# A change to a kernel

A Trainium2 kernel in raw Bass. Each change is traced through the code before it is run; then its result is given, and at the end why.

## The inputs

From the reference program:

~~~python
kernel_name = 'mk_vit_tower_d4_tok_img256_r4_88068c'
~~~

The reference program's inputs, by name, type and shape:

~~~text
x: float32 [128, 64, 64, 1]
L0_tok_p_w: float32 [32, 3]
L0_tok_p_b: float32 [32]
L0_tok_fw: float32 [4, 2, 32, 32, 12, 12, 2]
L0_tok_w1_w: float32 [4, 32, 32]
L0_tok_w1_b: float32 [4, 32]
L0_tok_w2_w: float32 [4, 32, 32]
L0_tok_w2_b: float32 [4, 32]
L0_tok_q1_w: float32 [4, 32]
L0_tok_q1_b: float32 [4]
L0_tok_q2_w: float32 [1, 4]
L0_tok_q2_b: float32 [1]
L0_attn_q_weight: float32 [64, 64]
L0_ffn_gate_w: float32 [64, 8]
L0_ffn_gate_b: float32 [8]
L0_ffn_w1: float32 [8, 64, 256]
L0_ffn_b1: float32 [8, 256]
L0_ffn_w2: float32 [8, 256, 64]
L0_ffn_b2: float32 [8, 64]
L1_attn_wqv_w: float32 [1536, 64]
L1_attn_wqv_b: float32 [1536]
L1_attn_wk: float32 [8, 64]
L1_attn_fanin_w: float32 [64, 64]
L1_attn_fanin_b: float32 [64]
L1_ffn_router_w: float32 [8, 64]
L1_ffn_w1: float32 [8, 64, 64]
L1_ffn_b1: float32 [8, 64]
L1_ffn_w2: float32 [8, 64, 64]
L1_ffn_b2: float32 [8, 64]
L2_attn_Wqkv: float32 [192, 64]
L2_attn_ln1_g: float32 [64]
L2_attn_ln1_b: float32 [64]
L2_attn_W1: float32 [64, 64]
L2_attn_b1: float32 [64]
L2_attn_W2: float32 [64, 64]
L2_attn_b2: float32 [64]
L2_attn_ln2_g: float32 [64]
L2_attn_ln2_b: float32 [64]
L2_ffn_Wr: float32 [64, 8]
L2_ffn_br: float32 [8]
L2_ffn_W1: float32 [8, 64, 128]
L2_ffn_b1: float32 [8, 128]
L2_ffn_W2: float32 [8, 128, 64]
L2_ffn_b2: float32 [8, 64]
L2_ffn_gamma: float32 [64]
L2_ffn_beta: float32 [64]
L3_attn_w_norm1: float32 [64]
L3_attn_w_qkv: float32 [64, 192]
L3_attn_w_out: float32 [64, 64]
L3_attn_b_out: float32 [64]
L3_attn_w_norm2: float32 [64]
L3_ffn_W_gat: float32 [64, 16]
L3_ffn_att_src: float32 [4, 4]
L3_ffn_att_dst: float32 [4, 4]
L3_ffn_b_gat: float32 [16]
L3_ffn_ln_gamma: float32 [16]
L3_ffn_ln_beta: float32 [16]
L3_ffn_W1: float32 [4, 64, 128]
L3_ffn_b1: float32 [4, 128]
L3_ffn_W2: float32 [4, 128, 64]
L3_ffn_b2: float32 [4, 64]
L3_ffn_edge_index: int32 [2, 262144]
~~~

## The kernel

This version passes the check below. Parts that the changes do not touch are left out, as marked.

~~~python
import itertools
import numpy as np
from contextlib import ExitStack, contextmanager
import concourse.bass as bass
from concourse import mybir
F32 = mybir.dt.float32
I32 = mybir.dt.int32
BF16 = mybir.dt.bfloat16
F16 = mybir.dt.float16
ALU = mybir.AluOpType
ACT = mybir.ActivationFunctionType
AX = mybir.AxisListType.X
P = 128
# ... lines 14 to 31 left out
        self.ident, self.ones, self.upto, self.before, self.iota = c["ident"], c["ones"], c["upto"], c["before"], c["iota"]
# ... lines 33 to 118 left out
    sp = np.zeros((4, KQ, KYG, KX, 2, GI))
# ... lines 120 to 842 left out
def pick_first_of(c, v, t, val, key, pick, tmp, e):
# ... lines 844 to 846 left out
    c.link(v.tensor_tensor(pick, val, bc(key, e), ALU.is_equal))
    c.link(v.tensor_tensor(pick, pick, order, ALU.mult))
    c.link(v.tensor_reduce(tmp, pick, AX, ALU.max))
    c.link(v.tensor_tensor(pick, pick, bc(tmp, e), ALU.is_equal))
# ... lines 851 to 1012 left out
def experts(t, name, make_gate, E, F, act_fn, w1, b1, w2, b2, pick, base, finish, gain=None, shift=None, beside=None, late=None):
# ... lines 1014 to 1019 left out
    with ExitStack() as ctx:
# ... lines 1021 to 1038 left out
        with t.stage(*names, *gate_sems, "f_loaded", "row_placed", "row_out", "pool_first0", "pool_first1") as (block, own, centred, squared, var_ready, std_ready, x_ready, xt_turned, xt_moved, l_done, each_ready,
# ... lines 1040 to 1063 left out
            def _(pe):
# ... lines 1065 to 1093 left out
                def spreads(p):
# ... lines 1095 to 1097 left out
                    if shared == 1:
                        for j in range(2):
# ... lines 1100 to 1102 left out
                            pe.matmul(g_bank[j][:, :], pick[half, 2 * v + j, :], gate_t[half, g % 2, :], start=True, stop=True).then_inc(g_spread, 1)
                    else:
                        if p >= 2:
                            pe.wait_ge(gated, 2 * (p - 1))
                        pe.matmul(g_bank[p % 2][:, :], pick[0:4 * E, v, :], gate_t[0:4 * E, g % 2, :], start=True, stop=True).then_inc(g_spread, 1)
# ... lines 1108 to 2176 left out
NODES = NB * S
EDGES = 262144
LISTED = EDGES + NODES
COLS = LISTED // P
RUN = 64
CHUNKS_E = LISTED // (P * RUN)
ROWS = LISTED // RUN
HD, EX = 4, 4
# ... lines 2185 to 2187 left out
PICKS = 7
TURNED = PICKS * PICK_COLS
ASKED = RUN - TURNED
# ... lines 2191 to 2348 left out
def graph_table(t, d, start, wg, att_src, att_dst, el, keep, flag, far, first, begin, tab):
    nc = t.nc
    CK = TILES // IT
    BANKS = -(-CHUNKS_E // 4)
    with ExitStack() as ctx:
# ... lines 2354 to 2357 left out
        bits = sb("bits", [P, CHUNKS_E, TURNED], I32)
        near = sb("near", [P, CHUNKS_E, TURNED])
        near_t = sb("near_t", [TURNED, CHUNKS_E * P], F16)
# ... lines 2361 to 2366 left out
        with t.stage(*names) as (block, asked, where_in, starts_kept, loaded, own, near_ready, near_turned, near_moved, near_kept, centred, squared, var_ready, std_ready,
# ... lines 2368 to 2385 left out
            def _(pe):
                def turn_near(b):
                    if b >= 2:
                        pe.wait_ge(near_moved, b - 1)
                    for c in range(4 * b, min(4 * b + 4, CHUNKS_E)):
# ... lines 2391 to 2415 left out
            def _(act):
                def move_near(b):
                    width = (min(4 * b + 4, CHUNKS_E) - 4 * b) * P
# ... lines 2419 to 2435 left out
            def _(v):
# ... lines 2437 to 2440 left out
                    c.link(v.tensor_tensor(prod[:], wg, a[0:D], ALU.mult))
                    c.link(v.tensor_reduce(tab_w[:, 16 + HD * n:16 + HD * (n + 1)], prod[:].rearrange("p (h e) -> p h e", e=EX), AX, ALU.add))
                v.wait_ge(loaded, 32)
                sources = el[:, 1:COLS + 1, 0].rearrange("p (c j) -> p c j", j=RUN)[:, :, ASKED:RUN]
                c.link(v.tensor_scalar(bits[:], sources, NEAR * P - 1, None, ALU.bitwise_and))
                v.tensor_copy(near[:], bits[:]).then_inc(near_ready, 1)
                v.wait_ge(near_ready, 1)
                def norm(i):
                    hi, xi = t.h[:, i * IT:(i + 1) * IT, :], x[:, i % 2]
                    c.link(v.tensor_reduce(mean, hi, AX, ALU.add))
                    c.link(v.tensor_scalar(mean, mean, -1.0 / D, None, ALU.mult))
                    if i >= 2:
                        v.wait_ge(xt_turned, G * (i - 1))
                    v.tensor_tensor(xi, hi, bc(mean, D), ALU.add).then_inc(centred, 1)
                    v.wait_ge(squared, i + 1)
                    c.link(v.tensor_reduce(var, t.n_tmp[:], AX, ALU.add))
                    v.tensor_scalar(var, var, 1.0 / D, 1e-5, ALU.mult, ALU.add).then_inc(var_ready, 1)
                    v.wait_ge(std_ready, i + 1)
                    c.link(v.reciprocal(mean, var))
                    v.tensor_tensor(xi, xi, bc(mean, D), ALU.mult).then_inc(x_ready, 1)
                    v.wait_ge(x_ready, i + 1)
                for i in range(CK):
                    norm(i)
                    if i == 0:
                        c.link(v.tensor_copy(nodef[:], el[:, :, 1]))
                        c.link(v.tensor_scalar(begin[:], nodef[:, 1:2], float(NODES - 1), None, ALU.min))
                        c.link(v.tensor_copy(first[:], begin[:]))
                    if i == 1:
                        c.link(v.tensor_tensor(keep[:], nodef[:, 1:COLS + 1], nodef[:, 0:COLS], ALU.is_equal))
                        c.link(v.tensor_scalar(flag[:], keep[:], -1.0, 1.0, ALU.mult, ALU.add))
                    if i == 2:
                        c.link(v.tensor_scalar(bits[:], sources, 9, None, ALU.logical_shift_right))
                        c.link(v.tensor_copy(far[:], bits[:]))
def graph_attention(t, d, start, wg, att_src, att_dst, b_gat, gamma, beta, scores):
    nc = t.nc
    NEG = -1e30
    with ExitStack() as outer:
        tail3 = t.sb("g_tail3", [P, 3, 20], ctx=outer)
        sb = lambda name, shape, dt=F32: t.sb("g_" + name, shape, dt, ctx=outer)
        el = sb("el", [P, COLS + 1, 2], I32)
        keep = sb("keep", [P, COLS])
        flag = sb("flag", [P, COLS])
        far = sb("far", [P, CHUNKS_E, TURNED])
        first = sb("first", [P, 1], I32)
        begin = sb("begin", [P, 1])
        tab = sb("tab", [P, TILES, TB])
        graph_table(t, d, start, wg, att_src, att_dst, el, keep, flag, far, first, begin, tab)
        with ExitStack() as ctx:
            GB, LR, HB, LEAD = 3, 6, 3, 2
            TURNS = CHUNKS_E * PICKS
            WIDE = PICK_COLS * P
            sb = lambda name, shape, dt=F32: t.sb("g_" + name, shape, dt, ctx=ctx)
            g = sb("g", [P, GB, RUN, TB])
            g0 = sb("g0", [P, TB])
            fence = sb("fence", [P, RUN])
            own_score = sb("own_score", [P, 2, HD, RUN])
            e = sb("e", [P, HD, RUN])
            a = sb("a", [P, HD, RUN])
            m = sb("m", [P, 2, HD, RUN + 1])
            r = sb("r", [P, HD, RUN])
            vals = sb("vals", [P, HD, EX, RUN])
            st = sb("st", [P, 2, RUN, HD, EX + 2])
            near = sb("near", [P, LR, WIDE], F16)
            hot = sb("hot", [P, HB, NEAR, WIDE], BF16)
            apart = sb("apart", [P, 2, WIDE], F16)
            parts = sb("parts", [P, NEAR, 3, HD * EX, FAR], BF16)
            left = sb("left", [P, NEAR, FAR, HD * EX])
            mask = sb("mask", [P, TURNED, FAR])
            prod = sb("prod", [P, PICK_COLS, HD * EX, FAR])
            part = sb("part", [P, TURNED, HD * EX])
            names = ["own", "em", "ee_ready", "st_ready", "even_kept", "odd_kept", "hot_near", "hot_far", "apart_done", "picked_out", "chosen", "table_split", "pool_first0", "pool_row0", "pool_row1", "pool_row2"]
            names += [f"near_in{n}" for n in range(LR)]
            with t.stage(*names) as (block, own, em, ee_ready, st_ready, even_sent, odd_sent, hot_v, hot_a, apart_done, picked, chosen, table_split, first_in, *rest):
                gathered, near_in = rest[0:GB], rest[GB:]
                state_sent = (even_sent, odd_sent)
                @block.sync
                def _(sp):
                    def near_to(lo, hi):
                        for n in range(lo, hi):
                            if n >= LR:
                                sp.wait_ge(hot_v, n - LR + 1)
                                sp.wait_ge(hot_a, n - LR + 1)
                            sp.dma_start(near[:, n % LR, :], d["near"][n * WIDE:(n + 1) * WIDE].unsqueeze(0).broadcast_to([P, WIDE])).then_inc(near_in[n % LR], 16)
                    ahead = lambda c: min(PICKS * (c + 1) + LR - 1, TURNS)
                    near_to(0, ahead(-1))
                    for c in range(CHUNKS_E):
                        near_to(ahead(c - 1), ahead(c))
                        sp.wait_ge(st_ready, c + 1)
                        sp.dma_start(d["states"].rearrange("(p c j) f -> c p (j f)", p=P, j=RUN)[c], st[:, c % 2].rearrange("p j h f -> p (j h f)")).then_inc(state_sent[c % 2], 16)
                    for k in range(2):
                        sp.wait_ge(state_sent[k], 16 * len(range(k, CHUNKS_E, 2)))
                @block.gpsimd
                def _(p):
                    p.indirect_dma_start(out=g0[:], out_offset=None, in_=d["table"], in_offset=bass.IndirectOffsetOnAxis(ap=first[:, 0:1], axis=0)).then_inc(first_in, 16)
                    for c in range(CHUNKS_E):
                        if c >= GB:
                            p.wait_ge(st_ready, c - GB + 1)
                        for j in range(ASKED):
                            at = c * RUN + j + 1
                            p.indirect_dma_start(out=g[:, c % GB, j, :], out_offset=None, in_=d["table"], in_offset=bass.IndirectOffsetOnAxis(ap=el[:, at, 0:1], axis=0)).then_inc(gathered[c % GB], 16)
                    p.wait_ge(first_in, 16)
                    for k in range(GB):
                        p.wait_ge(gathered[k], 16 * ASKED * len(range(k, CHUNKS_E, GB)))
                @block.tensor
                def _(pe):
                    pe.wait_ge(table_split, 1)
                    for n in range(TURNS):
                        pe.wait_ge(hot_v, n + 1)
                        pe.wait_ge(hot_a, n + 1)
                        if n >= 4:
                            pe.wait_ge(chosen, n - 3)
                        for j in range(PICK_COLS):
                            out = t.bank[n % 4 * 2 + j // 2][:, j % 2 * 256:j % 2 * 256 + 256]
                            for k in range(NEAR):
                                for s in range(3):
                                    last = pe.matmul(out, hot[:, n % HB, k, j * P:(j + 1) * P], parts[:, k, s].rearrange("p f i -> p (f i)"), start=(k == 0 and s == 0), stop=(k == NEAR - 1 and s == 2))
                        last.then_inc(picked, 1)
                @block.scalar
                def _(act):
                    def hot_far(n):
                        act.wait_ge(near_in[n % LR], 16 * (n // LR + 1))
                        if n >= HB:
                            act.wait_ge(picked, n - HB + 1)
                        if n >= 1:
                            act.wait_ge(hot_a, n)
                        for k in range(2):
                            last = act.activation(apart[:, k], near[:, n % LR, :], ACT.Abs, bias=t.place[:, NEAR + 2 + k:NEAR + 3 + k])
                        last.then_inc(apart_done, 1)
                        act.wait_ge(apart_done, n + 1)
                        for k in range(2):
                            last = act.activation(hot[:, n % HB, 2 + k, :], apart[:, k], ACT.Relu, scale=-1.0, bias=1.0)
                        last.then_inc(hot_a, 1)
                    for n in range(LEAD):
                        hot_far(n)
                    for c in range(-1, CHUNKS_E):
                        if c >= 0:
                            act.wait_ge(em, c + 1)
                            act.activation(r[:], r[:], ACT.Exp).then_inc(ee_ready, 1)
                            act.activation(e[:], e[:], ACT.Exp).then_inc(ee_ready, 1)
                        for n in range(PICKS * (c + 1) + LEAD, min(PICKS * (c + 2) + LEAD, TURNS)):
                            hot_far(n)
                @block.vector
                def _(v):
                    q = Chain(v, own)
                    iota_far = t.iota[:, 0:FAR].unsqueeze(1).broadcast_to([P, TURNED, FAR])
                    def hot_near(n):
                        if n < TURNS:
                            v.wait_ge(near_in[n % LR], 16 * (n // LR + 1))
                            if n >= HB:
                                v.wait_ge(picked, n - HB + 1)
                            for k in range(2):
                                last = v.tensor_scalar(hot[:, n % HB, k, :], near[:, n % LR, :], t.place[:, k:k + 1], None, ALU.is_equal)
                            last.then_inc(hot_v, 1)
                    def mask_of(c):
                        q.link(v.tensor_tensor(mask[:], bc(far[:, c, :], FAR), iota_far, ALU.is_equal))
                    def choose(c, i):
                        n = PICKS * c + i
                        hot_near(n + LEAD)
                        v.wait_ge(picked, n + 1)
                        for b in range(2):
                            j = 2 * b
                            got = t.bank[n % 4 * 2 + b][:, :].rearrange("p (j f i) -> p j f i", j=2, f=HD * EX)
                            of = mask[:, PICK_COLS * i + j:PICK_COLS * i + j + 2, :].unsqueeze(2).broadcast_to([P, 2, HD * EX, FAR])
                            last = v.tensor_tensor(prod[:, j:j + 2], got, of, ALU.mult)
                        last.then_inc(chosen, 1)
                        v.wait_ge(chosen, n + 1)
                        at = ASKED + PICK_COLS * i
                        q.link(v.tensor_reduce(g[:, c % GB, at:at + PICK_COLS, 0:HD * EX], prod[:], AX, ALU.add))
                    def own_scores(c):
                        gp = g[:, c % GB, ASKED:RUN, :]
                        for k, w in enumerate((att_src, att_dst)):
                            q.link(v.tensor_tensor(part[:], gp[:, :, 0:HD * EX], w.unsqueeze(1).broadcast_to([P, TURNED, HD * EX]), ALU.mult))
                            q.link(v.tensor_reduce(gp[:, :, 16 + HD * k:16 + HD * (k + 1)], part[:].rearrange("p j (h e) -> p j h e", e=EX), AX, ALU.add))
                    t3 = tail3[:].rearrange("p a (h f) -> p a h f", f=EX + 1)
                    by_near = tab[:].rearrange("p (i n) f -> p n i f", n=NEAR)
                    for s in range(3):
                        for k in range(NEAR):
                            part_of = parts[:, k, s].rearrange("p f i -> p i f")
                            whole = by_near[:, k, :, 0:HD * EX] if s == 0 else left[:, k]
                            last = v.tensor_copy(part_of, whole)
                        q.link(last)
                        if s < 2:
                            for k in range(NEAR):
                                part_of = parts[:, k, s].rearrange("p f i -> p i f")
                                whole = by_near[:, k, :, 0:HD * EX] if s == 0 else left[:, k]
                                last = v.tensor_tensor(left[:, k], whole, part_of, ALU.subtract)
                            q.link(last)
                    v.sem_inc(table_split, 1)
                    for n in range(LEAD):
                        hot_near(n)
                    mask_of(0)
                    for i in range(PICKS):
                        choose(0, i)
                    own_scores(0)
                    for c in range(CHUNKS_E):
                        k, was = c % 2, 1 - c % 2
# ... lines 2637 to 2642 stand in the diff
                        v.wait_ge(gathered[c % GB], 16 * ASKED * (c // GB + 1))
                        q.link(v.tensor_tensor(a[:], gn[:, :, 20:24].rearrange("p j h -> p h j"), each(flag), ALU.mult))
                        for h in range(HD):
                            before = g0[:, 20 + h:21 + h] if c == 0 else own_score[:, was, h, RUN - 1:RUN]
                            last = v.tensor_tensor_scan(own_k[:, h, :], keep[:, now], a[:, h, :], before, ALU.mult, ALU.add)
# ... lines 2648 to 2653 stand in the diff
                        q.link(last)
                        q.link(v.tensor_copy(mk[:, :, 0:1], mk[:, :, 1:2] if c == 0 else m[:, was, :, RUN:RUN + 1]))
# ... lines 2656 to 2673 stand in the diff
                                last = v.tensor_tensor_scan(sk[:, :, h, f], r[:, h, :], new, before, ALU.mult, ALU.add)
# ... lines 2675 to 2683 stand in the diff
                    q.link(v.tensor_reduce(begin[:], flag[:], AX, ALU.max))
                    q.link(v.tensor_copy(tail3[:, 2, :], begin[:].broadcast_to([P, 20])))
        with ExitStack() as ctx:
            sb = lambda name, shape, dt=F32: t.sb("k_" + name, shape, dt, ctx=ctx)
            HALF = NODES // 2
            line = sb("line", [20, 3, P])
            mm = sb("mm", [20, P + 1])
            ww = sb("ww", [20, P])
            back = sb("back", [20, 2, P + 1])
            co = sb("co", [P, ST + 1])
            low = sb("low", [P, 3])
            x0 = sb("x0", [P, HALF], I32)
            x1 = sb("x1", [P, HALF], I32)
            pick = sb("pick", [P, NODES])
            end = sb("end", [P, TILES], I32)
            rowf = sb("rowf", [P, TILES])
            se = sb("se", [P, TILES, HD, EX + 2])
            sc_all = sb("sc", [P, TILES, ST + 1])
            mx = sb("mx", [P, TILES, HD])
            wa = sb("wa", [P, TILES, HD])
            wb = sb("wb", [P, TILES, HD])
            agg = sb("agg", [P, TILES, HD, EX])
            tmp = sb("tmp", [P, TILES, HD, EX])
            s1 = sb("s1", [P, TILES])
            s2 = sb("s2", [P, TILES])
            sc = sc_all[:, :, 0:ST].rearrange("p k (h f) -> p k h f", f=EX + 2)
            carry4 = co[:, 0:ST].rearrange("p (h f) -> p h f", f=EX + 2)
            with t.stage("f_loaded", "own", "staged", "pool_gathered", "turned", "add_done", "ex_done", "r_ready", "turn_done", "picked", "x_ready", "a_ready", "s_done", "s_moved", "diffs", "exped", "var_ready", "std_ready") as \
                    (block, loaded, own, staged, gathered, line_turned, row_diffs, row_exped, back_ready, back_turned, picked, floated, co_ready, sc_done, sc_moved, diffs, exped, var_ready, std_ready):
                @block.sync
                def _(sp):
                    for half in range(2):
                        if half:
                            sp.wait_ge(picked, 1)
                        for dst, off in ((x0, 0), (x1, 1)):
                            lo = half * HALF + off
                            sp.dma_start(dst[:], d["starts"][lo:lo + HALF].unsqueeze(0).broadcast_to([P, HALF])).then_inc(loaded, 16)
                    sp.wait_ge(loaded, 64)
                @block.gpsimd
                def _(p):
                    p.wait_ge(staged, 1)
                    for k in range(TILES):
                        p.indirect_dma_start(out=se[:, k].rearrange("p h f -> p (h f)"), out_offset=None, in_=d["states"], in_offset=bass.IndirectOffsetOnAxis(ap=end[:, k:k + 1], axis=0)).then_inc(gathered, 16)
                    p.wait_ge(gathered, 16 * TILES)
                @block.tensor
                def _(pe):
                    for k in range(3):
                        last = pe.transpose(t.bank[0][0:20, k * P:(k + 1) * P], tail3[:, k, :], t.ident[:, :])
                    last.then_inc(line_turned, 1)
                    pe.wait_ge(back_ready, 1)
                    for k in range(2):
                        last = pe.transpose(t.bank[1][:, k * 20:(k + 1) * 20], back[:, k, 0:P], t.ident[0:20, 0:20])
                    last.then_inc(back_turned, 1)
                    pe.wait_ge(co_ready, 1)
                    for b in range(4):
                        if b % 2 == 0:
                            pe.wait_ge(picked, b // 2 + 1)
                        for j in range(16):
                            k = b * 16 + j
                            last = pe.matmul(t.bank[2 + b][:, j * (ST + 1):(j + 1) * (ST + 1)], pick[:, k * P:(k + 1) * P], co[:], start=True, stop=True)
                        last.then_inc(sc_done, 1)
                @block.scalar
                def _(act):
                    act.wait_ge(row_diffs, 1)
                    act.activation(ww[:], ww[:], ACT.Exp).then_inc(row_exped, 1)
                    act.activation(line[:, 1, :], line[:, 1, :], ACT.Exp).then_inc(row_exped, 1)
                    for half in range(2):
                        act.wait_ge(loaded, 32 * (half + 1))
                        for x in (x0, x1):
                            act.activation(x[:].bitcast(F32), x[:], ACT.Copy).then_inc(floated, 1)
                    for b in range(4):
                        act.wait_ge(sc_done, b + 1)
                        act.activation(sc_all[:, 16 * b:16 * b + 16, :].rearrange("p k f -> p (k f)"), t.bank[2 + b][:, 0:16 * (ST + 1)], ACT.Copy).then_inc(sc_moved, 1)
                    act.wait_ge(diffs, 1)
                    act.activation(wa[:], wa[:], ACT.Exp).then_inc(exped, 1)
                    act.activation(wb[:], wb[:], ACT.Exp).then_inc(exped, 1)
                    act.wait_ge(var_ready, 1)
                    act.activation(s2[:], s2[:], ACT.Sqrt).then_inc(std_ready, 1)
                @block.vector
                def _(v):
# ... lines 2764 to 2792 left out
                    for half in range(2):
                        v.wait_ge(floated, 2 * (half + 1))
                        part = pick[:, half * HALF:(half + 1) * HALF]
# ... lines 2796 to 2873 left out
def tower_layout(inp):
# ... lines 2875 to 2887 left out
    for k, v in (("pick", one), ("pick_pairs", two), ("pick_four", one[0:4, 0:4])):
# ... lines 2889 to 2939 left out
def vit_tower(nc, const, fno_in, weights, edges, out):
    with ExitStack() as ctx:
# ... lines 2942 to 2947 left out
        for name, shape, dt in (("listed", [P, COLS, 2], I32), ("sorted1", [LISTED, 2], I32), ("sorted2", [LISTED + 1, 2], I32),
                                ("place1", [LISTED], I32), ("place2", [LISTED, 1], I32), ("starts", [NODES + 1], I32),
                                ("table", [NODES, TB], F32), ("states", [LISTED, ST], F32), ("carries", [ROWS + 1, ST], F32),
                                ("near", [CHUNKS_E * TURNED * P], F16)):
# ... lines 2952 to 2968 left out
        with ExitStack() as sending:
            by_row = Scatter(t, sending, "by_row", ranks.pos, ranks.by_column, d["sorted2"])
            experts(t, "e0", lambda ctx: TopOneGate(t, ctx, w["e0_gate"][:], w["e0_gate_b"][:]), 8, 256, ACT.Relu, w["e0_w1"], w["e0_b1"], w["e0_w2"], w["e0_b2"], w["pick"], None, "guard",
# ... lines 2972 to 2977 left out
            experts(t, "e2", lambda ctx: ImageGate(t, ctx, w["e2_gate"][:]), 8, 128, ACT.Gelu, w["e2_w1"], w["e2_b1"], w["e2_w2"], w["e2_b2"], w["pick"], "own", "norm", w["e2_gamma"][:], w["e2_beta"][:],
# ... lines 2979 to 3009 left out
~~~

## The check

Each version is built for the chip and then run in the instruction-level simulator with its race detector on. The run must end, and the outputs must be finite and agree with the reference within bounds. A version can fail by a data race, a semaphore race, a deadlock, NaN or inf, wrong values, a read of memory that it has not written, or a refusal by the build. The simulator fills memory that was never written with NaN and refuses most reads of bytes that still belong to an earlier tile.

## Change 1, to the kernel above

~~~diff
--- before.py
+++ after.py
@@ -2637,6 +2637,11 @@
                         now = slice(c * RUN, (c + 1) * RUN)
                         gn, mk, sk, own_k = g[:, c % GB], m[:, k], st[:, k], own_score[:, k]
                         each = lambda x: x[:, now].unsqueeze(1).broadcast_to([P, HD, RUN])
+                        def pick(i):
+                            if c + 1 < CHUNKS_E:
+                                choose(c + 1, i)
+                        if c + 1 < CHUNKS_E:
+                            mask_of(c + 1)
                         q.link(v.tensor_scalar(fence[:], flag[:, now], NEG, None, ALU.mult))
                         if c == 0:
                             v.wait_ge(first_in, 16)
@@ -2648,6 +2653,7 @@
                         q.link(last)
                         q.link(v.tensor_tensor(e[:], own_k, gn[:, :, 16:20].rearrange("p j h -> p h j"), ALU.add))
                         q.link(v.scalar_tensor_tensor(e[:], e[:], 0.2, e[:], ALU.mult, ALU.max))
+                        pick(0)
                         for h in range(HD):
                             before = NEG if c == 0 else m[:, was, h, RUN:RUN + 1]
                             last = v.tensor_tensor_scan(mk[:, h, 1:RUN + 1], fence[:], e[:, h, :], before, ALU.add, ALU.max)
@@ -2656,18 +2662,19 @@
                         q.link(v.tensor_tensor(r[:], mk[:, :, 0:RUN], mk[:, :, 1:RUN + 1], ALU.subtract))
                         q.link(v.tensor_tensor(r[:], r[:], each(keep), ALU.mult))
                         v.tensor_tensor(e[:], e[:], mk[:, :, 1:RUN + 1], ALU.subtract).then_inc(em, 1)
-                        if c + 1 < CHUNKS_E:
-                            mask_of(c + 1)
-                            choose(c + 1, 0)
+                        pick(1)
                         v.wait_ge(ee_ready, 2 * c + 2)
                         q.link(v.tensor_tensor(r[:], r[:], each(keep), ALU.mult))
                         for h in range(HD):
                             last = v.tensor_tensor(vals[:, h], gn[:, :, h * EX:(h + 1) * EX].rearrange("p j f -> p f j"),
                                                    e[:, h, :].unsqueeze(1).broadcast_to([P, EX, RUN]), ALU.mult)
                         q.link(last)
+                        pick(2)
                         if c >= 2:
                             v.wait_ge(state_sent[k], 16 * (c // 2))
                         for h in range(HD):
+                            if h >= 1:
+                                pick(2 + h)
                             for f in range(EX + 1):
                                 new = vals[:, h, f, :] if f < EX else e[:, h, :]
                                 before = 0.0 if c == 0 else st[:, was, RUN - 1, h, f:f + 1]
@@ -2675,9 +2682,8 @@
                         q.link(last)
                         q.link(v.tensor_copy(sk[:, :, :, EX + 1], mk[:, :, 1:RUN + 1].rearrange("p h j -> p j h")))
                         v.sem_inc(st_ready, 1)
+                        pick(6)
                         if c + 1 < CHUNKS_E:
-                            for i in range(1, PICKS):
-                                choose(c + 1, i)
                             own_scores(c + 1)
                     v.tensor_copy(t3[:, 0], sk[:, RUN - 1, :, 0:EX + 1])
                     v.tensor_copy(t3[:, 1], sk[:, RUN - 1, :, EX + 1:EX + 2].broadcast_to([P, HD, EX + 1]))
~~~

### Trace

1. The hunks in order.
 - Hunk 1 adds a local `pick(i)` that guards `choose(c + 1, i)`, and moves `mask_of(c + 1)` to the top of the chunk (writes `mask`, reads `far`).
 - Hunk 2 puts `pick(0)` after the two `e` operations, before the `m` scans.
 - Hunk 3 puts `pick(1)` after the `em` increment, `pick(2)` after `vals`, and `pick(3)`, `pick(4)`, `pick(5)` in the state scan loop at h = 1, 2, 3. It drops the old mask and choose(0) block.
 - Hunk 4 puts `pick(6)` after `v.sem_inc(st_ready, 1)` and drops the loop over turns 1..6.
 - Through `choose` these touch PSUM banks 0..7, `prod`, `hot`, `near`, slot (c+1)%3 of `g`, and semaphores `hot_v`, `picked`, `chosen`, `near_in`.

2. Sizes. TILES is 64, as four banks of 16 tiles show, so NODES = 8192. LISTED = 262144 + 8192 = 270336, and CHUNKS_E = 270336 / 8192 = 33. TURNS = 33 * 7 = 231. Every chunk before the last therefore runs all the picks.

3. Does the new name hide something needed? `def pick(i)` is local to the Vector function, while `pick = sb("pick", ...)` belongs to the enclosing function and is assigned later for another stage. `c` in the closure is the current chunk when called. `last` inside `choose` is its own local, so `q.link(last)` after the scans still names the h = 3 scan. No clash.

4. Is `mask` overwritten while still read? The readers for chunk c are the multiplies in `choose(c, i)`, and each ends with `v.wait_ge(chosen, n + 1)`. All seven for chunk c finished in the preceding iteration or prologue. The link in `mask_of` orders the write before the new readers.

5. Is slot (c+1)%3 of `g` free? At c = 0 the picks write slot 1, columns ASKED..63. Gathers write only j < ASKED. At c = 2 they write slot 0, last read in chunk 0. The slot being read, c%3, is different, and `own_scores(c + 1)` still follows all seven picks.

6. Can `pick(0)` run before `em`? At c = 0 it is n = 7 and needs `picked` >= 8, hence `hot_a` >= 8, from `hot_far(7)`. ScalarE's c = -1 pass covers n = 2..8 before it waits for `em` 1. `hot_far(7)` is thus available, and `hot_near(7)` was done in prologue turn 5. This place gets through.

7. What does the near-row feed allow? Sync issues `near_to(0, ahead(-1))`, with ahead(-1) = 7*0 + 6 - 1 = 5: rows 0..4. At c = 0 it issues `near_to(5, 12)`: rows 5..11. Next comes `sp.wait_ge(st_ready, c + 1)`, i.e. st_ready >= 1, then the state store. Row 12 belongs to `near_to(12, 19)`, behind that wait in Sync's program order. Row 11 waits for `hot_v` and `hot_a` >= 6, which the prologue supplies.

8. Which rows do the moved picks demand? `choose(1, i)` has n = 7 + i and calls `hot_near(n + LEAD)`, row 9 + i.
 - i = 0: row 9, issued.
 - i = 1: row 10, issued.
 - i = 2: row 11, issued.
 - i = 3: row 12, slot 0, `v.wait_ge(near_in[0], 16 * (12 // 6 + 1))` = 48.
 Slot 0 has received rows 0 and 6 only, so `near_in[0]` is 32.

9. Could `st_ready` reach 1 from elsewhere? Its increment in the printed code is `v.sem_inc(st_ready, 1)`, after the whole h loop. `pick(3)` sits in that loop at h = 1, so Vector is blocked before it. Sync waits for st_ready 1, and Vector waits for row 12 from Sync. ScalarE also stalls in `hot_far(12)` on the same semaphore, and gpsimd stops at c = 3 on st_ready. No DMA in flight adds to `near_in[0]`.

10. Did the earlier order avoid this? The old code ran only `choose(c + 1, 0)` before `st_ready` (row 9 at c = 0) and turns 1..6 after it, when Sync could move on. The limit matches LR - 1 = 5 rows beyond 7(c+1), enough for picks 0..2 only.

11. Remaining places. `pick(1)` and `pick(2)` need `hot_far(8)` and `hot_far(9)`. Row 8 is already done, and row 9 follows the two Exps released by `em` 1, with row 9 loaded. `pick(1)` touches neither `r` nor `e` while ScalarE exponentiates them. The bank reuse guard `chosen >= n - 3` is unchanged.

12. Weighing: the cycle between Vector's `near_in[0] >= 48` and Sync's `st_ready >= 1` is met in the first chunk on every schedule. The mask, slot and bank accesses before it are ordered. The forecast is a deadlock at `pick(3)`, c = 0.

Verdict before the run: it deadlocks (chance of passing: 2 in 100).

### Result

The version deadlocked.

~~~text
DeadlockException: Deadlock detected!
simulate(): machine quiescent with 5 timeline(s) still parked — deadlock:
  Core 0: DVE waits for SP, SP waits for DVE.
  Core 0: DVE is stuck at I-96536 (EventSemaphore, just before kernel.py:2592): near_in0 (Sem224) is 32 and must be >= 48. SP I-78301 (DMACopy, kernel.py:2523) would add 16, but comes 2 instructions after I-78298, where SP is stuck; 36 more instructions would add to it.
  Core 0: SP is stuck at I-78298 (DMACopy, kernel.py:2529): st_ready (Sem237) is 0 and must be >= 1. DVE I-96583 (EventSemaphore, just before kernel.py:2592) would add 1, but comes 34 instructions after I-96536, where DVE is stuck; 32 more instructions would add to it.
  Core 0: PE is stuck at I-83238 (EventSemaphore, just before kernel.py:2556): hot_near (Sem234) is 12 and must be >= 13. DVE I-96538 (TensorScalarPtr, kernel.py:2592) would add 1, but comes 2 instructions after I-96536, where DVE is stuck; 218 more instructions would add to it.
  Core 0: PL is stuck at I-79353 (RegisterMove, just before kernel.py:2540): st_ready (Sem237) is 0 and must be >= 1. DVE I-96583 (EventSemaphore, just before kernel.py:2592) would add 1, but comes 34 instructions after I-96536, where DVE is stuck; 32 more instructions would add to it.
  Core 0: ACT is stuck at I-94504 (EventSemaphore, just before kernel.py:2567): near_in0 (Sem224) is 32 and must be >= 48. SP I-78301 (DMACopy, kernel.py:2523) would add 16, but comes 2 instructions after I-78298, where SP is stuck; 36 more instructions would add to it.
~~~

## Trying a fix

Steps 7 to 9 found this cycle: DVE needs `near_in0` at 48 but it is 32, and SP waits for `st_ready` 1 while it is 0, ahead of its row 12 copy. The repair tried here feeds every row that `pick(0)` to `pick(5)` demand before that wait.

~~~diff
--- before.py
+++ after.py
@@ -2522,5 +2522,5 @@
                                 sp.wait_ge(hot_a, n - LR + 1)
                             sp.dma_start(near[:, n % LR, :], d["near"][n * WIDE:(n + 1) * WIDE].unsqueeze(0).broadcast_to([P, WIDE])).then_inc(near_in[n % LR], 16)
-                    ahead = lambda c: min(PICKS * (c + 1) + LR - 1, TURNS)
+                    ahead = lambda c: min(PICKS * (c + 2) + LEAD - 1, TURNS)
                     near_to(0, ahead(-1))
                     for c in range(CHUNKS_E):
~~~

Before `st_ready` c + 1 Sync now issues rows through 7c + 14, exactly the row of `pick(5)`. That row waits for `hot_v` and `hot_a` at 7c + 9, supplied by `choose(c, 6)` and by the ScalarE pass ahead of `em` c + 1. The risk is a new cycle through the delayed state store, but its feed needs only those earlier counts. Slot guards stay unchanged, and `pick(6)` follows the increment, so a pass is likely. Chance of passing: 93 in 100.

The patched version passed the check.

The run confirms that the first-chunk cycle is gone and that all 33 chunks end with values in bounds; the patched version was not run on a chip. The patch cures the fault and adds no wait. Every moved pick stays. It gives up only a little slack: Sync now issues up to three more near rows ahead of a state store (fewer at the last two, where `TURNS` caps the rows), behind counts that earlier work supplies. The printed code shows no other place to mend.

## Why change 1 failed

The rule comes from the code: each queue meets its waits in program order, so a feed that stops at `st_ready` must first issue every row that Vector consumes before it raises `st_ready`. Before the change the highest such row was that of `choose(c + 1, 0)`, which `ahead` covered. A chip would hang too (not run). The Trainium skill's page on debugging hangs lists unsatisfiable semaphore waits as a usual cause.

The trace in hindsight. Steps 7 to 9 decided it. Vector's stop at `near_in0` 48, the row 12 wait at the start of `pick(3)`, with `hot_near` at 12, confirms that picks 0..2 got through, as steps 6, 8 and 11 held. The stalls of ScalarE in `hot_far(12)` and of gpsimd at c = 3 are confirmed as well. The TILES value in step 2 was inferred from the printed loops and is not needed for the cycle. The clean findings on `mask` and the slots of `g` (steps 4 and 5) rest on the code, and the patched version, which keeps these picks, agrees. Step 10 gave the limit that the patch raises.

To carry over. When work that consumes a prefetched row moves ahead of a semaphore increment, compute the highest row the feeding queue has issued before its own wait on that semaphore, and compare it with the highest row now demanded.
